# A change to a kernel

A Trainium2 kernel in raw Bass. Each change is traced through the code before it is run; then its result is given, and at the end why.

## The inputs

From the reference program:

~~~python
kernel_name = 'mk_seq_postln_d2_jaxref_r8_5c4605'
~~~

The reference program's inputs, by name, type and shape:

~~~text
L0_attn_x: float32 [4, 1024, 128]
L0_attn_in_proj_w: float32 [4, 384, 128]
L0_attn_in_proj_b: float32 [4, 384]
L0_attn_out_proj_w: float32 [4, 128, 128]
L0_attn_out_proj_b: float32 [4, 128]
L0_attn_ffn1_w: float32 [4, 512, 128]
L0_attn_ffn1_b: float32 [4, 512]
L0_attn_ffn2_w: float32 [4, 128, 512]
L0_attn_ffn2_b: float32 [4, 128]
L0_attn_ln1_w: float32 [4, 128]
L0_attn_ln1_b: float32 [4, 128]
L0_attn_ln2_w: float32 [4, 128]
L0_attn_ln2_b: float32 [4, 128]
L0_attn_final_w: float32 [128]
L0_attn_final_b: float32 [128]
L0_ffn_w1_w: float32 [512, 128]
L0_ffn_w1_s: float32 [512]
L0_ffn_w2_w: float32 [512, 128]
L0_ffn_w2_s: float32 [512]
L0_ffn_h1_w: float32 [512, 512]
L0_ffn_h1_s: float32 [512]
L0_ffn_h2_w: float32 [512, 512]
L0_ffn_h2_s: float32 [512]
L0_ffn_w3_w: float32 [128, 512]
L0_ffn_w3_s: float32 [128]
L1_attn_Wq: float32 [128, 128]
L1_attn_bq: float32 [128]
L1_attn_Wk: float32 [128, 128]
L1_attn_bk: float32 [128]
L1_attn_Wv: float32 [128, 128]
L1_attn_bv: float32 [128]
L1_attn_Wp: float32 [128, 128]
L1_attn_bp: float32 [128]
L1_attn_lambda_q1: float32 [8, 1, 8]
L1_attn_lambda_k1: float32 [8, 1, 8]
L1_attn_lambda_q2: float32 [8, 1, 8]
L1_attn_lambda_k2: float32 [8, 1, 8]
L1_ffn_switch_w: float32 [128, 8]
L1_ffn_switch_b: float32 [8]
L1_ffn_w1: float32 [8, 128, 512]
L1_ffn_b1: float32 [8, 512]
L1_ffn_w2: float32 [8, 512, 128]
L1_ffn_b2: float32 [8, 128]
~~~

## The kernel

This version passes the check below. Parts that the changes do not touch are left out, as marked.

~~~python
import concourse.bass as bass
from concourse import mybir
from contextlib import ExitStack
import numpy as np
F32 = mybir.dt.float32
BF16 = mybir.dt.bfloat16
ALU = mybir.AluOpType
ACT = mybir.ActivationFunctionType
AX = mybir.AxisListType
P = 128
B, T, D = 4, 1024, 128
LAYERS = 4
HEADS, HD = 16, 8
PAIRS = HEADS // 2
FF = 512
FT = FF // P
EXPERTS = 8
QT = T // P
HALF = T // 2
EPS = 1e-5
SCALE = HD ** -0.5
LAMBDA_INIT = 0.8
X, Y = 0, 1
HROWS = 64
Q_PARTS = (0, 0, 0, 1, 2, 1)
K_PARTS = (1, 2, 0, 0, 0, 1)
PART_ROWS = len(Q_PARTS) * HD
ALIBI_ROW = PART_ROWS
MAX_ROW = ALIBI_ROW + 6
EXTRA_ROWS = HROWS - PART_ROWS
BLOCKS = HROWS // HD
EARLY = 4 * HD
MASKED = -1e30
LOWEST = -3e38
LN1_W, LN1_B, LN2_W, LN2_B, BQ, BK, B1 = 0, 1, 2, 3, 4, 5, 6
N_COLS = B1 + FT
BV, BO, B2 = 0, 1, 2
S_W1, S_W2, S_H1, S_H2, T_BQ, T_BK = 0, 4, 8, 12, 16, 17
N_TCOLS = 18
FIN_W, FIN_B, S_W3, T_BV, T_BP = range(5)
def build(nc, x_in, layer_wi, layer_wo, layer_f1, layer_f2, layer_cols, layer_rows,
# ... lines 42 to 45 left out
    with ctx:
        def sb(name, shape, dt=F32):
            return ctx.enter_context(nc.sbuf_tensor(name, shape, dt))
# ... lines 49 to 101 left out
        KM = sb("k_pass_one", [P, 2, T], BF16)
        KS = sb("k_pass_two", [P, 2, T], BF16)
        QM = sb("q_pass_one", [P, 2, 2, T], BF16)
        QS = sb("q_pass_two", [P, 2, 2, T], BF16)
# ... lines 106 to 121 left out
        psum = ctx.enter_context(nc.psum_tensor("psum", [P, 8 * 512], F32))
        def bank(i, n=1):
            return psum[:, i * 512:(i + n) * 512]
        q_rows = nc.dram_tensor("q_rows", (4, BLOCKS, D, T), BF16, kind="Internal").ap()
        k_rows = nc.dram_tensor("k_rows", (4, BLOCKS, D, T), BF16, kind="Internal").ap()
        def signals(stage, names):
            sems = {n: ctx.enter_context(nc.semaphore(f"{stage}_{n}")) for n in names.split()}
            return sems
        def clear(eng, stages):
            for stage in stages:
                for sem in stage.values():
                    eng.sem_clear(sem)
        waited = ctx.enter_context(nc.semaphore("waited"))
        LN = " stats moments var rstd xhat"
        S0 = signals("setup", "loaded written memset lambda_step lambda_exp")
        SL = signals("load", "x")
        ATT = ("load ring_full ring_free st_full exp_done pv_done v_staged o_evac o_step normed last_step"
               " max_ready max_step max_found m_loaded0 m_loaded1 s_loaded0 s_loaded1 max_rows0 max_rows1")
        SPROJ = signals("project", "loaded turned xnT qk v q32 k32 part1 rest part2 part3 v_ready written written_rest" + LN)
        SATT = [signals(f"attention{w}", ATT) for w in range(2)]
        SIDE = [signals(f"side{w}", "full free loaded prefetched x0 scaled sum bias bias2 gelu part1 rest part2 part3 written" + LN)
                for w in range(2)]
        SF = signals("differential", "mixed attn_turned attnT bias proj resid" + LN)
        ST = signals("tern", "turned xnT gate up silu hidden h1 g1 h2 g2 w3 scaled sum" + LN)
        SM = signals("moe", "turned xnT loaded0 loaded1 logits step gate hidden gelu y tmp acc stored lexp" + LN)
        def wait_alone(eng, sem, value):
            eng.wait_ge(sem, value)
            if not isinstance(value, int):
                eng.sem_inc(waited, 1)
        def layer_norm_vector(v, s, src, dst, norms=0):
            for t in range(QT):
                nc.vector.bn_stats(stats[:, t, :], src[:, t, :]).then_inc(s["stats"], 1)
            v.wait_ge(s["stats"], QT * (norms + 1))
            for t in range(QT):
                nc.vector.bn_aggr(mv[:, t, :], stats[:, t, :]).then_inc(s["moments"], 1)
            v.wait_ge(s["moments"], QT * (norms + 1))
            nc.vector.tensor_scalar(var_eps[:, :], mv[:, :, 1], EPS, None, ALU.add).then_inc(s["var"], 1)
            v.wait_ge(s["rstd"], norms + 1)
            for t in range(QT):
                nc.vector.tensor_scalar(dst[:, t, :], src[:, t, :], mv[:, t, 0:1], rstd[:, t:t + 1],
                                        ALU.subtract, ALU.mult).then_inc(s["xhat"], 1)
        def layer_norm_pool(g, s):
            g.wait_ge(s["var"], 1)
            nc.gpsimd.tensor_tensor(rstd[:, :], var_eps[:, :], neg_half[:, :], ALU.pow).then_inc(s["rstd"], 1)
        def turn_tensor(pe, ready, signal, src, b0):
            for t in range(QT):
                if ready is not None:
                    pe.wait_ge(ready, t + 1)
                nc.tensor.transpose(bank(b0 + t // 4)[:, (t % 4) * P:(t % 4 + 1) * P], src[:, t, :],
                                    ident[:, :]).then_inc(signal, 1)
        with nc.Block() as block:
            LOADS = [(ident, ident_in), (identb, identb_in), (causal, causal_in), (later, later_in),
                     (tw1, tern_w1), (tw2, tern_w2), (th1, tern_h1), (th2, tern_h2), (tw3, tern_w3),
                     (tcols, tail_cols), (sw, switch_w), (eb1, moe_b1), (dwi, diff_w), (dwo, diff_wp)]
            SPREAD = [(trows, tail_rows), (lam, lambdas), (swb, switch_b), (eb2, moe_b2)]
            @block.sync
            def _(sp):
                for dst, src in LOADS:
                    sp.dma_start(dst[:], src).then_inc(S0["loaded"], 16)
                for dst, src in SPREAD:
                    sp.dma_start(dst[:], src).then_inc(S0["loaded"], 16)
                for i in range(4):
                    sp.dma_start(q_rows[i, len(Q_PARTS):], q_extra[i // 2]).then_inc(S0["written"], 16)
                    sp.dma_start(k_rows[i, len(Q_PARTS):], k_extra).then_inc(S0["written"], 16)
                sp.wait_ge(S0["loaded"], 16 * (len(LOADS) + len(SPREAD)))
                sp.wait_ge(S0["written"], 16 * 8)
            @block.gpsimd
            def _(g):
                nc.gpsimd.memset(QM[:], 0.0).then_inc(S0["memset"], 1)
                nc.gpsimd.memset(QS[:], 0.0).then_inc(S0["memset"], 1)
                nc.gpsimd.memset(zeros[:], 0.0).then_inc(S0["memset"], 1)
                nc.gpsimd.memset(minus_one[:], -1.0).then_inc(S0["memset"], 1)
                nc.gpsimd.memset(neg_half[:], -0.5).then_inc(S0["memset"], 1)
                for e in range(EXPERTS):
                    nc.gpsimd.memset(rank[:, e:e + 1], float(EXPERTS - e)).then_inc(S0["memset"], 1)
                for v_aug in v_augs:
                    nc.gpsimd.memset(v_aug[:, :, :, HD:HD + 1], 1.0).then_inc(S0["memset"], 1)
# ... lines 199 to 217 left out
            def _(a):
                a.wait_ge(S0["lambda_step"], 4)
                nc.scalar.activation(lam_exp[:, :, :], lam_sum[:, :, :], ACT.Exp).then_inc(S0["lambda_exp"], 1)
        def write_parts(sp, kind, w, part, first, last, signal):
            for src, dst, order in ((q_part, q_rows, Q_PARTS), (k_part, k_rows, K_PARTS)):
                blocks = [i for i in range(len(order)) if order[i] == part]
                step = blocks[1] - blocks[0] if len(blocks) > 1 else 1
                sp.dma_start(dst[2 * kind + w, blocks[0]:blocks[-1] + 1:step, first:last, :]
                             .rearrange("b r t -> r b t"),
                             src[first:last, part, :].unsqueeze(1)
                             .broadcast_to([last - first, len(blocks), T])).then_inc(signal, 16)
# ... lines 229 to 238 left out
                def _(sp):
                    clear(sp, clears)
                    if causal_kind:
                        for dst, src in ((next_cols, layer_cols), (wi, layer_wi), (next_rows, layer_rows)):
                            sp.dma_start(dst[:], src[0]).then_inc(s["loaded"], 16)
                    for part in range(3):
                        sp.wait_ge(s[("part1", "part2", "part3")[part]], 4)
                        write_parts(sp, kind, w, part, 0, EARLY, s["written"])
# ... lines 247 to 277 left out
                def _(g):
                    if causal_kind:
                        layer_norm_pool(g, s)
# ... lines 281 to 323 left out
        def side_entries(entries, item, tick, pace):
            table = {}
            for name, items, ticks in entries:
                table[name] = (int(np.ceil(tick)), item)
                item += items
                tick += ticks * pace if items else ticks
            return table, item, tick
        NORM_TICKS = 15
        SIDE_BANK = 7
        FFN_STEPS = ([(("turn", h), 1, 1) for h in range(2)] + [(("proj", h), 1, 1) for h in range(2)]
# ... lines 334 to 336 left out
        RESIDUAL_STEPS = [("norm", 0, NORM_TICKS + 4), ("sum", 0, 5), ("norm2", 0, NORM_TICKS + 4)]
        PROJECT_STEPS = ([("norm", 0, NORM_TICKS)] + [(("turn", h), 1, 1.5) for h in range(2)]
                         + [((o, h), 1, 1) for h in range(2) for o in ("q", "k")]
                         + [(("v", h), 1, 1) for h in range(2)] + [("split", 0, 4), ("end", 0, 3)])
        PROJECT_LOADS = ((wi, layer_wi), (next_cols, layer_cols), (next_rows, layer_rows))
        FFN_LOADS = ((cols, layer_cols), (rows, layer_rows), (wo, layer_wo), (f1, layer_f1), (f2, layer_f2))
# ... lines 343 to 351 left out
            v.wait_ge(s["moments"], QT * (norms + 1))
            nc.vector.tensor_scalar(var_eps[:, :], mv[:, :, 1], EPS, None, ALU.add).then_inc(s["var"], 1)
            for t in range(QT):
                if t % 2 == 0:
                    yield tick + NORM_TICKS - 3 + t // 2
                if t == 0:
                    v.wait_ge(s["rstd"], norms + 1)
                nc.vector.tensor_scalar(dst[:, t, :], src[:, t, :], mv[:, t, 0:1], rstd[:, t:t + 1],
                                        ALU.subtract, ALU.mult).then_inc(s["xhat"], 1)
        def side_norm_pool(g, s, norms, tick):
            yield tick + 5
            g.wait_ge(s["var"], norms + 1)
            nc.gpsimd.tensor_tensor(rstd[:, :], var_eps[:, :], neg_half[:, :], ALU.pow).then_inc(s["rstd"], 1)
        class Side:
            def __init__(self, w, ffn, project, start, pace, load=None, prefetch=None, residual=None, parts_free=None):
                self.residual = residual
                self.w, self.ffn, self.project, self.load, self.prefetch = w, ffn, project, load, prefetch
                self.parts_free = parts_free
                item, tick = 0, start
                if ffn:
                    self.F, item, tick = side_entries(FFN_STEPS, item, tick, pace)
                if residual is not None:
                    self.R, item, tick = side_entries(RESIDUAL_STEPS, item, tick, pace)
                if project:
                    self.J, item, tick = side_entries(PROJECT_STEPS, item, tick, pace)
                self.items, self.end = item, tick
            def sync(self, sp):
                s = SIDE[self.w]
                if self.load is not None:
                    yield 0
                    for dst, src in PROJECT_LOADS:
                        sp.dma_start(dst[:], src[self.load]).then_inc(s["loaded"], 16)
                if self.project:
                    for part in range(3):
                        yield (self.J["v", 1][0], self.J["end"][0], self.J["end"][0] + 3)[part]
                        sp.wait_ge(s[("part1", "part2", "part3")[part]], 4)
                        write_parts(sp, 0, self.w, part, 0, D, s["written"])
                    sp.wait_ge(s["written"], 16 * 6)
                if self.residual is not None:
                    yield self.F["proj", 0][0] + 1
                    sp.wait_ge(s["free"], 2)
                    sp.dma_start(attns[self.w][:, :, :], x_in[self.residual]).then_inc(s["x0"], 16)
                if self.prefetch is not None:
                    yield float("inf")
                    sp.wait_ge(s["free"], self.items)
                    for dst, src in FFN_LOADS:
                        sp.dma_start(dst[:], src[self.prefetch]).then_inc(s["prefetched"], 16)
                    sp.wait_ge(s["prefetched"], 16 * len(FFN_LOADS))
            def tensor(self, pe):
                s, w = SIDE[self.w], self.w
                dst = bank(SIDE_BANK)
                def due(step):
                    if step[1]:
                        pe.wait_ge(s["free"], step[1])
                def turn(src, h):
                    for t in range(4 * h, 4 * h + 4):
                        mm = nc.tensor.transpose(dst[:, token_rows(t)], src[:, t, :], ident[:, :])
                    mm.then_inc(s["full"], 1)
                if self.ffn:
# ... lines 411 to 432 left out
                    for h in range(2):
# ... lines 434 to 436 left out
                        for t in range(4 * h, 4 * h + 4):
                            if t % 2 == 0 and t % 4:
                                yield self.F["ffn2", h][0] + 1
                            for f in range(FT):
# ... lines 441 to 464 left out
            def scalar(self, a):
                s = SIDE[self.w]
                src = bank(SIDE_BANK)
                def copy(dst, step, scale=1.0, bias=0.0):
                    a.wait_ge(s["full"], step[1] + 1)
                    nc.scalar.activation(dst, src, ACT.Identity, bias=bias, scale=scale).then_inc(s["free"], 1)
# ... lines 471 to 484 left out
                        yield last[0] + 1.5
                        a.wait_ge(s["free"], last[1] + 1)
                        nc.scalar.activation(hidA[:, :, hs], hidA[:, :, hs], ACT.Gelu).then_inc(s["gelu"], 1)
                if self.project:
                    if self.load is not None:
                        a.wait_ge(s["loaded"], 16 * len(PROJECT_LOADS))
                    for h in range(2):
                        yield self.J["turn", h][0] + 0.5
                        copy(xnT[:, h * HALF:(h + 1) * HALF], self.J["turn", h],
                             next_cols[:, LN1_W:LN1_W + 1], next_cols[:, LN1_B:LN1_B + 1])
                    for h in range(2):
                        hs = slice(h * HALF, (h + 1) * HALF)
                        yield self.J["k", h][0] + 0.5
                        copy(k32[:, hs], self.J["k", h], bias=next_cols[:, BK:BK + 1])
                        if h == 0 and self.parts_free:
                            a.wait_ge(*self.parts_free)
                        a.wait_ge(s["free"], self.J["k", h][1] + 1)
                        for full_, part in ((q32, q_part), (k32, k_part)):
                            nc.scalar.activation(part[:, 0, hs], full_[:, hs], ACT.Identity).then_inc(s["part1"], 1)
                            yield self.J["k", h][0] + 1
                    for h in range(2):
                        hs = slice(h * HALF, (h + 1) * HALF)
                        for i, (full_, part) in enumerate(((q32, q_part), (k32, k_part))):
                            yield self.J["v", h][0] + 2 + i
                            a.wait_ge(s["rest"], 2 * h + i + 1)
                            nc.scalar.activation(part[:, 1, hs], full_[:, hs], ACT.Identity).then_inc(s["part2"], 1)
            def gpsimd(self, g):
                s, x = SIDE[self.w], xs[self.w]
                if self.ffn:
                    yield 0
                    nc.gpsimd.tensor_tensor(xb[:, :, :], x[:, :, :], over_tiles(rows[:, BO, :], QT), ALU.add)\
                        .then_inc(s["bias"], 1)
                    yield from side_norm_pool(g, s, 0, self.F["norm"][0])
                    g.wait_ge(s["free"], self.F["proj", 1][1] + 1)
                    nc.gpsimd.tensor_tensor(xb[:, :, :], x[:, :, :], over_tiles(rows[:, B2, :], QT), ALU.add)\
                        .then_inc(s["bias2"], 1)
                if self.residual is not None:
                    yield from side_norm_pool(g, s, 1, self.R["norm"][0])
                    g.wait_ge(s["x0"], 16)
                    nc.gpsimd.tensor_tensor(xb[:, :, :], attns[self.w][:, :, :],
                                            over_tiles(trows[:, FIN_B, :], QT), ALU.add).then_inc(s["sum"], 1)
                    yield from side_norm_pool(g, s, 2, self.R["norm2"][0])
                if self.project:
                    yield from side_norm_pool(g, s, int(self.ffn), self.J["norm"][0])
            def vector(self, v):
                s, x, v_aug = SIDE[self.w], xs[self.w], v_augs[self.w]
                src = bank(SIDE_BANK)
                def add_up(step, h, ready):
                    v.wait_ge(s[ready], 1)
                    v.wait_ge(s["full"], step[1] + 1)
                    nc.vector.tensor_tensor(x[:, 4 * h:4 * h + 4, :], xb[:, 4 * h:4 * h + 4, :],
                                            tokens(src), ALU.add).then_inc(s["free"], 1)
                if self.ffn:
                    for h in range(2):
                        yield self.F["proj", h][0] + 0.5
                        add_up(self.F["proj", h], h, "bias")
                    v.wait_ge(s["free"], self.F["proj", 1][1] + 1)
                    yield from side_norm(v, s, x, xhat, 0, self.F["norm"][0])
                    for h in range(2):
                        yield self.F["ffn2", h][0] + 1.5
                        add_up(self.F["ffn2", h], h, "bias2")
                    v.wait_ge(s["free"], self.F["ffn2", 1][1] + 1)
                if self.residual is not None:
                    yield from side_norm(v, s, x, xhat, 1, self.R["norm"][0])
                    yield self.R["sum"][0]
# ... lines 550 to 587 left out
        def beside(generator):
            pending = [0]
            def run(tick):
                while pending[0] is not None and pending[0] <= tick:
                    pending[0] = next(generator, None)
            return run
        def attention_stage(kind, w, clears, fresh=False, side=None, head=False, tail=False):
            s, attn = SATT[w], attns[w]
            H = int(head)
            full = kind == 1
            HALF_TILES = (QT, QT if full else QT // 2)
            NC = sum(HALF_TILES)
            NS = 2 * NC
            NG = NC // 2
            DIAG = [] if full else [4, 5, 6, 7, 8, 9, 10, 11]
# ... lines 603 to 605 left out
            def loads(u, par):
                return 32 * u + 64 - 32 * par - (64 * H if par == 0 else 0)
            def loads_one(u, par):
                return 32 * u + 64 - 32 * par - 64 * H
            def sent(pairs, half):
                return 32 * (pairs - H * half)
            def sequence(u):
                return w if u < PAIRS else 1 - w
            def chunk(c):
                half, j = (1, c) if c < QT else (0, c - QT)
                return half, j, 0 if full else max(0, (j - 4 * half) * P)
            def score(i):
                if i < 16:
                    half, r, h, kb = 1, i // 4, (i // 2) % 2, i % 2
                elif full:
                    half, r, h, kb = 0, (i - 16) // 4, (i // 2) % 2, i % 2
                else:
                    half, r, h, kb = 0, (i - 16) // 2, i % 2, 0
                return half, r, h, kb, (r + 1) * P if (not full and kb == half) else 4 * P
            def flags(where):
                cur = where in ("first", "inner", "last")
                nxt = where in ("before", "first", "inner")
                prev = where in ("inner", "last", "after")
                return cur, nxt, prev
            RING = 3
            RING_BANKS = (0, 1, 2)
            ST_RING = 3
            OT_TILES = 4 if full else 2
            def ring_items(where):
                cur, nxt, prev = flags(where)
                place, slots_ = 0, []
                for c in range(NC):
                    items = []
                    if cur and c == MT0:
                        items.append(("max0", 0))
                    if nxt and c == MT1:
                        items.append(("max1", 0))
                    if nxt:
                        items += [("score", 2 * c), ("score", 2 * c + 1)]
                    if prev and c == OT0:
                        items += [("out0", t) for t in range(0, 4, OT_TILES)]
                    if cur and c == OT1:
                        items += [("out1", t) for t in range(0, 4, OT_TILES)]
                    slots_.append([(what, i, place + n) for n, (what, i) in enumerate(items)])
                    place += len(items)
                return slots_
            def uses(where):
                return sum(len(items) for items in ring_items(where))
            def place_of(where, what, i=0):
                return [p for items in ring_items(where) for w, j, p in items if (w, j) == (what, i)][0]
            WHERE = ("before", "first") + ("inner",) * (PAIRS - 2) + ("inner" if tail else "last", "after")
            def ring_base(u):
                return sum(uses(WHERE[i]) for i in range(H, u + 1))
            def tick_of(u):
                return (u + 1 - H) * NC
            def ring_bank(item):
                return bank(RING_BANKS[item % RING])
            def chunk_bank(item):
                return bank(3 + item % ST_RING)
            def walk(step):
                for u in range(H - 1, PAIRS + 1):
                    step(u, u % 2, WHERE[u + 1])
            def no_side(tick):
                pass
            with nc.Block() as block:
                @block.sync
                def _(sp):
                    def head_rows(rows_, head_):
                        first = head_ % HEADS * HD
                        return rows_[2 * kind + sequence(head_ // 2), :, first:first + HD, :]
                    def load_queries(dst, u, par, signal):
                        for h in range(2):
                            sp.dma_start(dst[HROWS * h:HROWS * (h + 1), par, h, :], head_rows(q_rows, 2 * u + h))\
                                .then_inc(signal, 16)
                    def load_keys(dst, u, par, signal):
                        for h in range(2):
                            sp.dma_start(dst[HROWS * h:HROWS * (h + 1), par, :], head_rows(k_rows, 2 * u + h))\
                                .then_inc(signal, 16)
                    def load_pass_one(u, par, wait):
                        if wait:
                            sp.wait_ge(s["max_ready"], 2 * (u - 1 - H))
                        load_queries(QM, u, par, m_loaded[par])
                        load_keys(KM, u, par, m_loaded[par])
                    def load_pass_two(u, par, wait):
                        if wait:
                            sp.wait_ge(s["exp_done"], (u - 1) * 2 * NC)
                        load_queries(QS, u, par, s_loaded[par])
                        load_keys(KS, u, par, s_loaded[par])
                    def max_rows(u, par, half):
                        step_, what = (u, "max0") if half == 0 else (u - 1, "max1")
                        sp.wait_ge(s["ring_free"], ring_base(step_) + place_of(WHERE[step_ + 1], what) + 1)
                        if u >= H:
                            sp.wait_ge(s_loaded[par], loads(u, par))
                        for h in range(2):
                            r = HROWS * h + MAX_ROW
                            sp.dma_start(QS[r:r + 2, par, h, half * HALF:(half + 1) * HALF],
                                         maxT[8 * h:8 * h + 8, half, :]).then_inc(max_sent[half], 16)
                    run_side = beside(side.sync(sp)) if side else no_side
                    if fresh:
                        sp.wait_ge(SPROJ["written"], 16 * 6)
                    if not head:
                        load_pass_one(0, 0, False)
                    if fresh:
                        for part in range(3):
                            write_parts(sp, kind, w, part, EARLY, D, SPROJ["written_rest"])
                    if not head:
                        load_pass_two(0, 0, False)
                        load_pass_one(1, 1, False)
                    clear(sp, clears)
                    run_side(0)
                    if not head:
                        max_rows(0, 0, 1)
                    if fresh:
                        sp.wait_ge(SPROJ["written_rest"], 16 * 6)
                    for u in range(PAIRS):
                        tick = tick_of(u)
                        if u + 1 < PAIRS + tail:
                            load_pass_two(u + 1, (u + 1) % 2, u > 0)
                        if u + 2 < PAIRS:
                            load_pass_one(u + 2, u % 2, u + 2 - 1 - H > 0)
                        run_side(tick + 1)
                        max_rows(u, u % 2, 0)
                        run_side(tick + MT0 + 1)
                        if tail and u + 2 == PAIRS:
                            run_side(10 ** 6)
                            load_pass_one(PAIRS, 0, True)
                        if u + 1 < PAIRS + tail:
                            max_rows(u + 1, (u + 1) % 2, 1)
                        run_side(tick + MT1 + 1)
                    if tail:
                        load_pass_one(PAIRS + 1, 1, True)
                        sp.wait_ge(m_loaded[1], loads_one(PAIRS + 1, 1))
                    run_side(float("inf"))
                    for half in range(2):
                        sp.wait_ge(max_sent[half], sent(PAIRS + (half if tail else 0), half))
                @block.gpsimd
                def _(g):
                    def stage_values(u, par, wait):
                        if wait:
                            g.wait_ge(s["pv_done"], (u - 1) * NG)
                        if u == PAIRS:
                            g.wait_ge(SIDE[1 - w]["free"], side.J["v", 1][1] + 1)
                        h = 2 * u % HEADS
                        nc.gpsimd.tensor_copy(v_pair[:, par], v_augs[sequence(u)][:, :, h:h + 2, :])\
                            .then_inc(s["v_staged"], 1)
                    def split_max(w, half):
                        i = 2 * w + (1 - half)
                        g.wait_ge(s["max_found"], i + 1 - 2 * H)
                        nm = neg_max[:, half].rearrange("p t h -> p h t")
                        nc.gpsimd.tensor_copy(max_bf[:, half, :, 0, :], nm).then_inc(s["max_step"], 1)
                        g.wait_ge(s["max_step"], i + 1 - 2 * H)
                        nc.gpsimd.tensor_tensor(max_bf[:, half, :, 1, :], nm, max_bf[:, half, :, 0, :],
                                                ALU.subtract).then_inc(s["max_ready"], 1)
                    def normalise(w, half, step_, where):
                        e = 2 * w + (1 - half)
                        place = place_of(where, "out0" if half == 0 else "out1", 4 - OT_TILES)
                        g.wait_ge(s["ring_free"], ring_base(step_) + place + 1)
                        nc.gpsimd.tensor_tensor(o_sum[:, half], o_turned[:, half, :, :, 0], o_turned[:, half, :, :, 1],
                                                ALU.add).then_inc(s["o_step"], 1)
                        g.wait_ge(s["o_step"], 2 * e + 1)
# ... lines 766 to 768 left out
                        nc.gpsimd.tensor_tensor(
# ... lines 770 to 773 left out
                            .then_inc(s["normed"], 1)
                    run_side = beside(side.gpsimd(g)) if side else no_side
                    def step(u, par, where):
                        cur, nxt, prev = flags(where)
                        tick = tick_of(u)
                        if nxt:
                            stage_values(u + 1, 1 - par, prev)
                        run_side(tick + 1)
                        if prev and where != "after":
                            normalise(u - 1, 0, u, where)
                        run_side(tick + OT0 + 1)
                        if nxt:
                            split_max(u + 1, 1)
                        run_side(tick + QT)
                        if nxt:
                            split_max(u + 1, 0)
                        if cur:
                            normalise(u, 1, u, where)
                        run_side(tick + NC)
                    walk(step)
                    run_side(float("inf"))
                @block.tensor
                def _(pe):
                    run_side = beside(side.tensor(pe)) if side else no_side
                    def step(u, par, where):
                        cur, nxt, prev = flags(where)
                        base = ring_base(u)
                        def ring(place):
                            if base + place >= RING:
                                pe.wait_ge(s["ring_free"], base + place - RING + 1)
                            return ring_bank(base + place)
                        def values(v, vpar, i):
                            half, j, _ = chunk(2 * i)
                            first, last = j == 0, j + 2 == HALF_TILES[1 - half]
                            pe.wait_ge(s["exp_done"], 2 * (v * NC + 2 * i + 2))
                            if first and half == 1:
                                if v + 1 - H > 0:
                                    pe.wait_ge(s["v_staged"], v + 1 - H)
                                if v > 0:
                                    pe.wait_ge(s["o_evac"], 2 * v)
                            if first and half == 0:
                                pe.wait_ge(s["o_evac"], 2 * v + 1)
                            for h in range(2):
                                if first and not full and half == 0:
                                    nc.tensor.matmul(bank(6)[64 * h + 32:64 * h + 32 + HD + 1, 0:P],
                                                     v_pair[:, vpar, 1, h, :], zeros[:, :], start=True, stop=False,
                                                     skip_group_check=True)
                            for odd in range(2):
                                _, jj, c0 = chunk(2 * i + odd)
                                for h in range(2):
                                    r = 64 * h + 32 * odd
                                    mm = nc.tensor.matmul(
                                        bank(6)[r:r + HD + 1, c0:HALF], v_pair[:, vpar, jj, h, :],
                                        probs[:, (2 * i + odd) % 4, h, c0:HALF],
                                        start=first and c0 == 0, stop=last, skip_group_check=True)
                            mm.then_inc(s["pv_done"], 1)
                        def turn_out(v, half, tile, place):
                            e = 2 * v + (1 - half)
                            dst = ring(place)
                            pe.wait_ge(s["o_evac"], e + 1)
                            for t in range(tile, tile + OT_TILES):
                                mm = nc.tensor.transpose(dst[:, t * P:(t + 1) * P],
                                                         o_sb[:, 1 - half, t * P:(t + 1) * P], ident[:, :])
                            mm.then_inc(s["ring_full"], 1)
                        def turn_max(v, half, place):
                            dst = ring(place)
                            if v >= H:
                                pe.wait_ge(s["max_ready"], 2 * (v - H) + (1 - half) + 1)
                            nc.tensor.transpose(dst[0:16, 0:P // 2].bitcast(BF16),
                                                max_bf[:, half].rearrange("p h l t -> p (h l t)"),
                                                identb[:, :]).then_inc(s["ring_full"], 1)
                        for c, items in enumerate(ring_items(where)):
                            def scores(i, place):
                                half, r, h, kb, n = score(i)
                                if i == 0:
                                    if loads_one(u + 1, 1 - par) > 0:
                                        pe.wait_ge(m_loaded[1 - par], loads_one(u + 1, 1 - par))
                                dst = ring(place)
                                qt = 4 * half + r
                                nc.tensor.matmul(dst[:, 0:n], QM[:, 1 - par, h, qt * P:(qt + 1) * P],
                                                 KM[:, 1 - par, kb * HALF:kb * HALF + n],
                                                 start=True, stop=True).then_inc(s["ring_full"], 1)
                            def chunk_scores(h):
                                half, j, c0 = chunk(c)
                                if h == 0 and (c == 0 or c == QT):
                                    if u >= H:
                                        pe.wait_ge(s_loaded[par], loads(u, par))
# ... lines 861 to 869 left out
                                if c in DIAG:
                                    mm = nc.tensor.matmul(dst[:, c0:c0 + P], identb[:, :], later[:, :],
                                                          start=False, stop=True)
                                mm.then_inc(s["st_full"], 1)
                            for what, i, place in items:
                                if what == "score" and i % 2 == 0:
                                    scores(i, place)
                                if what == "max0":
# ... lines 878 to 882 left out
                            for what, i, place in items:
                                if what == "score" and i % 2 == 1:
                                    scores(i, place)
                            if cur:
                                chunk_scores(1)
                            if prev and c == 1:
                                values(u - 1, 1 - par, NG - 1)
                            if cur and c >= 3 and c % 2 == 1:
                                values(u, par, (c - 3) // 2)
                            for what, i, place in items:
                                if what == "out0":
                                    turn_out(u - 1, 0, i, place)
                                if what == "out1":
                                    turn_out(u, 1, i, place)
                            run_side(tick_of(u) + c)
                    walk(step)
                    run_side(float("inf"))
                @block.scalar
                def _(a):
                    def evacuate(v, half, groups, wait):
                        e = 2 * v + (1 - half)
                        a.wait_ge(s["pv_done"], groups)
                        if wait:
                            a.wait_ge(s["normed"], e - 1)
                        nc.scalar.activation(o_sb[:, 1 - half, :], bank(6), ACT.Identity).then_inc(s["o_evac"], 1)
                    run_side = beside(side.scalar(a)) if side else no_side
                    def step(u, par, where):
                        cur, nxt, prev = flags(where)
                        for c in range(NC):
                            run_side(tick_of(u) + c)
                            if cur:
                                half, j, c0 = chunk(c)
                                if u > 0 or c >= 4:
                                    a.wait_ge(s["pv_done"], u * NG + c // 2 - 1)
                                for h in range(2):
                                    item = 2 * (u * NC + c) + h
                                    a.wait_ge(s["st_full"], item + 1)
                                    nc.scalar.activation(probs[:, c % 4, h, c0:HALF], chunk_bank(item)[:, c0:HALF],
                                                         ACT.Exp).then_inc(s["exp_done"], 1)
                            if prev and c == 1:
                                evacuate(u - 1, 0, u * NG, True)
                            if cur and c == 9:
                                evacuate(u, 1, u * NG + 4, u > 0)
                    walk(step)
                    run_side(float("inf"))
                @block.vector
                def _(v):
                    run_side = beside(side.vector(v)) if side else no_side
                    def step(u, par, where):
                        base = ring_base(u)
                        def full_bank(place):
                            v.wait_ge(s["ring_full"], base + place + 1)
                            return ring_bank(base + place)
                        def find_max(half, place):
                            v.wait_ge(s["ring_free"], base + place + 1)
                            nb = 2 if full or half == 1 else 1
                            nc.vector.tensor_reduce(neg_max[:, half], parts[:, half, :, :, 0:nb], op=ALU.max,
                                                    axis=AX.X, negate=True).then_inc(s["max_found"], 1)
                        def copy_max(pair, half, place):
                            src = full_bank(place)
                            if sent(pair, half) > 0:
                                v.wait_ge(max_sent[half], sent(pair, half))
                            nc.vector.tensor_copy(maxT[:, half, :], src[0:16, 0:P // 2].bitcast(BF16))\
                                .then_inc(s["ring_free"], 1)
                        def copy_out(w, half, tile, place):
                            src = full_bank(place).rearrange("p (t h g c) -> p t h g c", t=4, h=2, g=2)
                            if w > 0:
                                v.wait_ge(s["normed"], 2 * w - half)
                            ts = slice(tile, tile + OT_TILES)
                            nc.vector.tensor_copy(o_turned[:, half, ts].rearrange("p t h g c -> p t (h g) c"),
                                                  src[:, ts, :, :, 0:HD + 1].rearrange("p t h g c -> p t (h g) c"))\
                                .then_inc(s["ring_free"], 1)
                        def last_normalise(place):
                            v.wait_ge(s["ring_free"], base + place + 1)
                            nc.vector.tensor_tensor(o_sum[:, 0], o_turned[:, 0, :, :, 0], o_turned[:, 0, :, :, 1],
                                                    ALU.add).then_inc(s["last_step"], 1)
                            v.wait_ge(s["last_step"], 1)
                            nc.vector.reciprocal(o_rec[:, 0], o_sum[:, 0, :, :, HD]).then_inc(s["last_step"], 1)
                            v.wait_ge(s["last_step"], 2)
                            nc.vector.tensor_tensor(
                                attn[:, 0:4, D - 2 * HD:D].rearrange("p t (h d) -> p t h d", h=2),
                                o_sum[:, 0, :, :, 0:HD],
                                o_rec[:, 0].unsqueeze(3).broadcast_to([P, 4, 2, HD]), ALU.mult)\
                                .then_inc(s["normed"], 1)
                        for c, items in enumerate(ring_items(where)):
                            run_side(tick_of(u) + c)
                            for what, i, place in items:
                                if what == "score":
# ... lines 971 to 992 left out
                                if what == "out1":
                                    copy_out(u, 1, i, place)
                                if what == "out0" and where == "after" and i == 4 - OT_TILES:
                                    last_normalise(place)
                    walk(step)
                    run_side(float("inf"))
        def turned_half(a, turned, signal, dst, b0, h, scale=1.0, bias=0.0):
            a.wait_ge(turned, 4 * (h + 1))
            nc.scalar.activation(dst[:, h * HALF:(h + 1) * HALF], bank(b0 + h), ACT.Identity, bias=bias,
                                 scale=scale).then_inc(signal, 1)
        def token_rows(t):
            return slice((t % 4) * P, (t % 4 + 1) * P)
        def tokens(b_):
            return b_.rearrange("p (t d) -> p t d", t=4)
        def over_tiles(row, n):
            return row.unsqueeze(1).broadcast_to([P, n, row.shape[-1]])
        def output_projection(s, w, w_out, bias_row):
            x, attn = xs[w], attns[w]
            def tensor(pe):
                turn_tensor(pe, None, s["attn_turned"], attn, 0)
                for t in range(QT):
                    if t % 4 == 0:
                        pe.wait_ge(s["attnT"], t // 4 + 1)
                    nc.tensor.matmul(bank(2 + t // 4)[:, token_rows(t)], xnT[:, t * P:(t + 1) * P], w_out[:, :],
                                     start=True, stop=True).then_inc(s["proj"], 1)
            def scalar(a):
                for h in range(2):
                    turned_half(a, s["attn_turned"], s["attnT"], xnT, 0, h)
            def gpsimd(g):
                nc.gpsimd.tensor_tensor(xb[:, :, :], x[:, :, :], over_tiles(bias_row, QT), ALU.add)\
                    .then_inc(s["bias"], 1)
            def vector(v):
                v.wait_ge(s["bias"], 1)
                for h in range(2):
                    v.wait_ge(s["proj"], 4 * (h + 1))
                    nc.vector.tensor_tensor(x[:, 4 * h:4 * h + 4, :], xb[:, 4 * h:4 * h + 4, :],
                                            tokens(bank(2 + h)), ALU.add).then_inc(s["resid"], 1)
                v.wait_ge(s["resid"], 2)
# ... lines 1031 to 1034 left out
            def hidden_layer(pe, w, src, signal, ready):
                pe.wait_ge(ready, 2 * FT)
                for n in range(2 * FT):
                    h, f = n // FT, n % FT
                    for i in range(FT):
                        mm = nc.tensor.matmul(bank(n), w[:, i, f * P:(f + 1) * P], src[:, i, h * HALF:(h + 1) * HALF],
                                              start=i == 0, stop=i == FT - 1)
                    mm.then_inc(signal, 1)
            with nc.Block() as block:
                @block.sync
                def _(sp):
                    clear(sp, clears)
                @block.gpsimd
                def _(g):
                    layer_norm_pool(g, s)
# ... lines 1050 to 1107 left out
                def _(sp):
                    clear(sp, clears)
                @block.gpsimd
                def _(g):
                    proj_gpsimd(g)
                    layer_norm_pool(g, s)
                @block.vector
                def _(v):
                    nc.vector.scalar_tensor_tensor(out=attn[:, :, 0:D // 2], in0=attn[:, :, D // 2:D],
                                                   scalar=lam_mean[:, 3:4], in1=attn[:, :, 0:D // 2],
                                                   op0=ALU.mult, op1=ALU.add).then_inc(s["mixed"], 1)
                    proj_vector(v)
                    layer_norm_vector(v, s, x, x)
                @block.scalar
                def _(a):
                    proj_scalar(a)
                @block.tensor
                def _(pe):
                    pe.wait_ge(s["mixed"], 1)
                    proj_tensor(pe)
        def experts_stage(seq, w, clears):
            s, x = SM, xs[w]
            loaded = (s["loaded0"], s["loaded1"])
            with nc.Block() as block:
                @block.sync
                def _(sp):
                    clear(sp, clears)
                    def load(e, par, wait):
                        if wait:
                            wait_alone(sp, s["y"], 2 * (e - 1))
                        sp.dma_start(ew1[:, par, :], moe_w1[e]).then_inc(loaded[par], 16)
                        sp.dma_start(ew2[:, par, :, :], moe_w2[e]).then_inc(loaded[par], 16)
                    load(0, 0, False)
                    load(1, 1, False)
                    with sp.Fori(2, EXPERTS - 1, 2) as e:
                        load(e, 0, True)
# ... lines 1144 to 1150 left out
                def _(g):
                    if w == Y:
                        for i in range(2):
                            g.wait_ge(s["var"], i + 1)
                            nc.gpsimd.tensor_tensor(rstd[:, :], var_eps[:, :], neg_half[:, :], ALU.pow)\
                                .then_inc(s["rstd"], 1)
                @block.tensor
                def _(pe):
# ... lines 1159 to 1163 left out
                    mm.then_inc(s["logits"], 1)
                    def expert(e, par, first, second=False):
                        hid = (hidA, hidB)[par]
                        pe.wait_ge(loaded[par], 16 * e + 32 - 16 * par)
# ... lines 1168 to 1183 left out
                    expert(0, 0, True)
                    expert(1, 1, False)
                    with pe.Fori(2, EXPERTS - 1, 2) as e:
                        expert(e, 0, False)
                        expert(e + 1, 1, False)
                @block.scalar
                def _(a):
# ... lines 1191 to 1194 left out
                    def expert(e, par, wait):
                        hid = (hidA, hidB)[par]
                        for n in range(2 * FT):
                            h, f = n // FT, n % FT
                            if wait and n == 0:
                                wait_alone(a, s["y"], 2 * e - 2)
                            wait_alone(a, s["hidden"], 2 * FT * e + n + 1)
                            nc.scalar.activation(hid[:, f, h * HALF:(h + 1) * HALF], bank(2 + n % 4),
                                                 ACT.Gelu_apprx_tanh, bias=eb1[:, e, f:f + 1]).then_inc(s["gelu"], 1)
                    expert(0, 0, False)
                    expert(1, 1, False)
                    with a.Fori(2, EXPERTS - 1, 2) as e:
                        expert(e, 0, True)
                        expert(e + 1, 1, True)
                @block.vector
                def _(v):
                    step = [0]
                    def then(ins):
                        step[0] += 1
                        ins.then_inc(s["step"], 1)
                        v.wait_ge(s["step"], step[0])
                    def per_token(a_):
                        return a_.unsqueeze(2).broadcast_to([P, QT, EXPERTS])
# ... lines 1218 to 1234 left out
                    def expert(e, first):
                        for h in range(2):
                            v.wait_ge(s["y"], 2 * e + h + 1)
                            if not first:
                                v.wait_ge(s["acc"], QT * e - 4 + 4 * h)
                            nc.vector.tensor_tensor(xhat[:, 4 * h:4 * h + 4, :], tokens(bank(6 + h)),
                                                    over_tiles(eb2[:, e, :], 4), ALU.add).then_inc(s["tmp"], 1)
                            v.wait_ge(s["tmp"], 2 * e + h + 1)
                            for t in range(4 * h, 4 * h + 4):
                                nc.vector.scalar_tensor_tensor(out=x[:, t, :], in0=xhat[:, t, :],
                                                               scalar=gate[:, t, bass.ds(e, 1)], in1=x[:, t, :],
                                                               op0=ALU.mult, op1=ALU.add).then_inc(s["acc"], 1)
                    expert(0, True)
                    with v.Fori(1, EXPERTS) as e:
                        expert(e, False)
                    v.wait_ge(s["acc"], QT * EXPERTS)
                    if w == Y:
                        layer_norm_vector(v, s, x, x, norms=1)
        with nc.Fori(0, B - 1, 2) as b:
            with nc.Block() as block:
                @block.sync
                def _(sp):
                    clear(sp, (S0, SM))
                    for w in range(2):
                        sp.dma_start(xs[w][:, :, :], x_in[b + w]).then_inc(SL["x"], 16)
                    sp.wait_ge(SL["x"], 32)
            project_stage(0, X, [SL])
            attention_stage(0, X, [], fresh=True, tail=True,
                            side=Side(Y, False, True, 2, 1.5, prefetch=0, parts_free=(SPROJ["written_rest"], 16 * 6)))
            with nc.Fori(0, LAYERS - 1) as l:
                attention_stage(0, Y, [SPROJ, SATT[X], SIDE[Y]], head=True, tail=True,
                                side=Side(X, True, True, 1, 1.0, load=l + 1))
                attention_stage(0, X, [SATT[Y], SIDE[X]], head=True, tail=True,
                                side=Side(Y, True, True, 1, 1.0, prefetch=l + 1))
            attention_stage(0, Y, [SATT[X], SIDE[Y]], head=True, side=Side(X, True, False, 1, 1, residual=b))
            ternary_stage(X, [SATT[Y], SIDE[X]])
            project_stage(1, X, [ST])
            attention_stage(1, X, [], fresh=True, side=Side(Y, True, False, 3, 2, residual=b + 1))
            ternary_stage(Y, [SPROJ, SATT[X], SIDE[Y]])
            project_stage(1, Y, [ST])
            attention_stage(1, Y, [], fresh=True)
            differential_stage(X, [SPROJ, SATT[Y]])
            experts_stage(b, X, [SF])
            differential_stage(Y, [SM])
            experts_stage(b + 1, Y, [SF])
def kernel(**inputs):
    import concourse.bacc as bacc
    from concourse.bass_utils import run_bass_kernel_spmd
    import ml_dtypes
    bf16 = np.dtype(ml_dtypes.bfloat16)
    g = {k: np.asarray(v) for k, v in inputs.items()}
    def a(name):
        return g["L0_attn_" + name]
    def columns(v):
        return v.reshape(-1, P).T
    def spread(v):
        return np.broadcast_to(v[None], (P,) + v.shape)
    def tiles(w):
        return w.reshape(-1, P, w.shape[-1]).transpose(1, 0, 2)
    def blocks(rows):
        lead = rows.shape[:-3]
        return np.moveaxis(rows.reshape(lead + (HEADS, -1, HD, T)), -3, -4).reshape(lead + (-1, D, T))
    layer_cols = np.stack([np.concatenate([
        columns(a("ln1_w")[i]), columns(a("ln1_b")[i]), columns(a("ln2_w")[i]), columns(a("ln2_b")[i]),
        columns(a("in_proj_b")[i, 0:D]), columns(a("in_proj_b")[i, D:2 * D]), columns(a("ffn1_b")[i])], 1)
        for i in range(LAYERS)])
    layer_rows = np.stack([spread(np.stack([a("in_proj_b")[i, 2 * D:], a("out_proj_b")[i], a("ffn2_b")[i]]))
# ... lines 1302 to 1342 left out
    }
    nc = bacc.Bacc("TRN2", target_bir_lowering=False, num_devices=1)
    args = []
    for name in arrays:
        arrays[name] = np.ascontiguousarray(arrays[name])
        args.append(nc.dram_tensor("in_" + name, arrays[name].shape, mybir.dt.from_np(arrays[name].dtype),
                                   kind="ExternalInput").ap())
    out = nc.dram_tensor("out", (B, P, QT, D), F32, kind="ExternalOutput").ap()
# ... lines 1351 to 1354 left out
~~~

## The check

Each version is built for the chip and then run in the instruction-level simulator with its race detector on. The run must end, and the outputs must be finite and agree with the reference within bounds. A version can fail by a data race, a semaphore race, a deadlock, NaN or inf, wrong values, a read of memory that it has not written, or a refusal by the build. The simulator fills memory that was never written with NaN and refuses most reads of bytes that still belong to an earlier tile. The race detector takes semaphore waits and drains, with what follows from them, as order. Queue order serves between TensorE's matmuls and transposes, except in the row-tile case below; on another engine it does not order a compute instruction's write after an earlier compute instruction's read, whatever the distance. It also counts as data races, when nothing orders them, two engines on one PSUM bank and 32-partition quadrant, reads included; two matmuls from different row tiles of one tiling mode into one bank and quadrant; and two Pool instructions in which different Q7 cores both read or both write the same 16 partitions, the cores being counted from each operand's start partition. A wait on an engine's compute instruction covers its earlier compute instructions. Most reads of SBUF or PSUM bytes last written under another tensor's name are refused, padding included.

## Change 1, to the kernel above

~~~diff
--- before.py
+++ after.py
@@ -378,7 +378,7 @@
             def sync(self, sp):
                 s = SIDE[self.w]
                 if self.load is not None:
-                    yield 0
+                    yield 14
                     for dst, src in PROJECT_LOADS:
                         sp.dma_start(dst[:], src[self.load]).then_inc(s["loaded"], 16)
                 if self.project:
@@ -511,7 +511,7 @@
             def gpsimd(self, g):
                 s, x = SIDE[self.w], xs[self.w]
                 if self.ffn:
-                    yield 0
+                    yield 14
                     nc.gpsimd.tensor_tensor(xb[:, :, :], x[:, :, :], over_tiles(rows[:, BO, :], QT), ALU.add)\
                         .then_inc(s["bias"], 1)
                     yield from side_norm_pool(g, s, 0, self.F["norm"][0])
~~~

### Trace

1. Hunk 1, `Side.sync`: the DMAs of `PROJECT_LOADS` (`wi`, `next_cols`, `next_rows`, 48 on `s["loaded"]`) move from tick 0 to tick 14. Hunk 2, `Side.gpsimd`: the first FFN instruction, `xb = x + rows[:, BO, :]` with +1 on `s["bias"]`, moves from tick 0 to tick 14. No bank, shape or operand changes.

2. How a yield becomes a place in the queue: `beside` starts `pending` at 0, and `run(tick)` resumes the generator while `pending[0] <= tick`. A yielded 14 is therefore emitted at the first `run_side` call with an argument of 14 or more. This fixes program order on each engine when the kernel is built.

3. Hunk 1 on the sync queue. The load is used by `Side(X, True, True, 1, 1.0, load=l + 1)`, with `head=True`, so H = 1. HALF_TILES = (8, 4), NC = 12, `tick_of(0)` = 0, `tick_of(1)` = 12. The calls for u=0 reach `MT0 + 1` and `MT1 + 1`; those for u=1 start at 13. MT0 and MT1 are on lines left out, but as chunk numbers they lie within 0..11, so the loads are emitted by about the second pair. The printed waiter is `a.wait_ge(s["loaded"], 16 * len(PROJECT_LOADS))` in `scalar`, after the last Gelu. FFN steps: turn at 1 and 2, proj at 3 and 4, then a norm of 15 ticks, so that wait comes past tick 20. Does anything the sync queue waits on before the load need the load? `exp_done`, `max_ready` and `ring_free` of pairs 0 and 1 do not. Hunk 1 alone orders its readers as before through `loaded`.

4. Hunk 2, the consumer. `Side.vector` with ffn yields `self.F["proj", 0][0] + 0.5`. `side_entries` from start 1 at pace 1 gives turn 0 at 1, turn 1 at 2, proj 0 at 3. The yield is 3.5. Vector's loop calls `run_side(tick_of(u) + c)` ahead of the items of chunk c, so at u=0, c=4 it emits `add_up`, whose first line is `v.wait_ge(s[ready], 1)` with ready = "bias". Everything Vector does from chunk 4 of pair 0 on is behind that wait.

5. Hunk 2, the producer. GpSimd's walk starts at u = H-1 = 0, where = "first" (cur and nxt, no prev). Its queue reads: `stage_values(1, 1, False)`; `run_side(1)`; no `normalise`; `run_side(OT0 + 1)`; `split_max(1, 1)`; `run_side(8)`; `split_max(1, 0)`; `normalise(0, 1, ...)`; `run_side(12)`. Then u=1: `stage_values`, `run_side(13)`, `normalise(0, 0, ...)`, `run_side(12 + OT0 + 1)`. Could the bias op come out during u=0? OT0 is on an unseen line but is compared with c in range(12), so OT0 + 1 is at most 12, and all arguments up to `run_side(13)` are under 14. The bias op is thus behind both `split_max` calls and `normalise(0, 1)`.

6. Can `split_max(1, 1)` finish without Vector passing chunk 4? It waits `max_found` >= i + 1 - 2H with i = 2, that is 1. `max_found` is incremented in `find_max`, a Vector instruction reducing `parts[:, 1, :, :, 0:2]`. Half 1 has scores 0..15, issued two per chunk, so the last of them (score 15) is in chunk 7. The call site is in the lines left out, but its complete inputs exist only after Vector's chunk 7 work, behind the bias wait at chunk 4. Even apart from this, `normalise(0, 1)` waits `ring_free` for `out1`, drained by Vector's `copy_out(u, 1, ...)`. That needs the u=0 `pv_done` and `evacuate(u, 1)` at c == 9, again after chunk 4.

7. Could `bias` already be 1? SIDE[X] is used first by this stage; the earlier `Side(Y, False, True, ...)` touches SIDE[Y] and skips the ffn branch. The only printed increment of `bias` for a Side is the moved one. So the value is 0 on the first trip of the layer loop.

8. The cycle: Vector waits for `bias` from GpSimd; GpSimd waits at `split_max` for `max_found` from Vector. TensorE soon stops on `ring_free` with a ring of 3, and ScalarE on `st_full`. No engine can release it.

9. Other users: the Side Y stage in the loop repeats the pattern, also with start 1. The stages before this one have no ffn side and are unchanged. A race from the late read of `rows` is not reached: the `prefetch` loads wait on `free` of all items.

10. Weighing: hunk 1 looks harmless, while hunk 2 closes a wait cycle on every schedule, in the first `attention_stage(0, Y, ...)` of the layer loop. The forecast is a deadlock.

Verdict before the run: it deadlocks (chance of passing: 2 in 100).

### Result

The version deadlocked.

~~~text
DeadlockException: Deadlock detected!
simulate(): machine quiescent with 54 timeline(s) still parked — deadlock:
  core 0 I-3525: parked on SemWait { wait: SyncWait { sync_type: semaphore, id: 148, ant_name: Some("attention1_ring_free"), wait_mode: sem_ge_imm, wait_value: Some(9), wait_reg: None }, receive_overhead_ns: 0 }
  core 0 I-3687: parked on SemWait { wait: SyncWait { sync_type: semaphore, id: 159, ant_name: Some("attention1_max_found"), wait_mode: sem_ge_imm, wait_value: Some(1), wait_reg: None }, receive_overhead_ns: 35 }
[cut]
~~~

## Trying a fix

Steps 4 to 8 found it. `attention1_max_found` at 1 is `split_max(1, 1)` of step 6, parked ahead of the moved bias instruction; `attention1_ring_free` at 9 fits eight drained items. The rest is cut. The second `yield 14` must fall before that `split_max`; the first may stay.

~~~diff
--- before.py
+++ after.py
@@ -512,5 +512,5 @@
                 s, x = SIDE[self.w], xs[self.w]
                 if self.ffn:
-                    yield 14
+                    yield 2
                     nc.gpsimd.tensor_tensor(xb[:, :, :], x[:, :, :], over_tiles(rows[:, BO, :], QT), ALU.add)\
                         .then_inc(s["bias"], 1)
~~~

Tick 2 is passed at `run_side(tick + OT0 + 1)`, ahead of `split_max`, if `OT0` is at least 1; that is likely, since `evacuate` for `out0` comes at chunk 1. In the opening step no `normalise` stands before it, so `bias` arrives without help from VectorE. The late loads stay at 14: they wait on early ring work only, and ScalarE waits on `loaded` after tick 20. The left-out `OT0` is the main risk, a small one. Chance of passing: 93 in 100.

The patched version passed the check.

The run confirms that the emission at tick 2, with the loads kept at 14, removes the deadlock; it was not run on a chip. The patch cures, but gives up the bias delay: Pool's order equals the original. "must" is too strong: a later `start` would also move `add_up` (untested). "early ring work only" omits `exp_done` and `max_ready`. `OT0`, guessed, is at least 1, as `values` for `out0` comes at chunk 1.

## Why change 1 failed

The rule comes from the code: `run_side` fixes each queue's order at build, and a queue stops at an unmet wait. Before the change, `yield 0` let `run_side(1)` emit the bias addition ahead of the first `split_max`, so Vector's `add_up` never waited on work behind itself. The semaphore cycle holds on any timing, so a chip would hang too (not run there).

The trace in hindsight. The forecast was right; steps 4 to 6 decided it. The result confirms Pool's stop in `split_max`, but the uncut lines do not confirm where step 8 has TensorE and ScalarE stop. TensorE's side work on bank 7 likely also needs a `free` from Vector's `add_up`, so it may have stopped there and not on `ring_free`. The parked `ring_free` wait at 9 may then be the sync queue's, in `max_rows`. `OT0`, `MT0`, `MT1` and the call of `find_max` are on left-out lines; for these, steps 3, 5 and 6 rely only on bounds of the chunk range and on the last input. Step 3, and with it the fix's "after tick 20", also takes the place of the norm in `FFN_STEPS` from a left-out line. Step 3 judged hunk 1 harmless. The patched version bears that out: it keeps hunk 1, has the bias addition back in its old place in Pool's order, and passes.

To carry over. When side work is moved to a later tick on one engine, compare its new place with the consumer's tick on the other engine. Then check whether any wait now ahead of the producer needs work that stands behind the consumer's wait.
